# A change to a kernel

A Trainium2 kernel in raw Bass. Each change is traced through the code before it is run; then its result is given, and at the end why.

## The inputs

From the reference program:

~~~python
kernel_name = 'mk_prb_d1_jaxref_r8_69f707'
~~~

The reference program's inputs, by name, type and shape:

~~~text
L0_attn_x: float32 [16, 256, 128]
L0_attn_W: float32 [128, 128]
L0_attn_b: float32 [128]
L0_ffn_gate_w: float32 [8, 128]
L0_ffn_expert_bias: float32 [8]
L0_ffn_w_up: float32 [8, 176, 128]
L0_ffn_w_down: float32 [8, 128, 176]
L0_ffn_shared_w_up: float32 [176, 128]
L0_ffn_shared_w_down: float32 [128, 176]
~~~

## The kernel

This version passes the check below. Parts that the changes do not touch are left out, as marked.

~~~python
from contextlib import ExitStack
import concourse.bass as bass
from concourse import mybir
ALU = mybir.AluOpType
ACT = mybir.ActivationFunctionType
F32 = mybir.dt.float32
BF16 = mybir.dt.bfloat16
I32 = mybir.dt.int32
U32 = mybir.dt.uint32
P = 128
D = 128
S = 256
E = 8
HID = 176
TAIL = HID - P
NH = E * HID
KT = NH // P
Q = 2
TILES = 4
CH = TILES * P
LN_EPS = 1e-5
ATT_EPS = 1e-7
W_AT, REST_AT, B_AT, EB_AT, EARLY = 0, D, D + 64, D + 65, D + 65 + E
SUP_AT, SDOWN_AT, STAIL_AT, LATE = 0, P, P + D, P + D + D
def moe_attention_kernel(nc, x, early, late, up, down, out):
    NCH = x.shape[0]
    with ExitStack() as ctx:
        def sb(name, shape, dt=F32):
            return ctx.enter_context(nc.sbuf_tensor(name, shape, dt))
        def ps(name, shape, dt=F32):
            return ctx.enter_context(nc.psum_tensor(name, shape, dt))
        def sem(name):
            return ctx.enter_context(nc.semaphore(name))
        early_sb = sb("early_sb", [P, EARLY])
        late_sb = sb("late_sb", [P, LATE])
        upT = sb("upT", [P, NH], BF16)
        downT = sb("downT", [P, KT, D], BF16)
        W_sb = early_sb[:, W_AT:W_AT + D]
        restT = early_sb[:, REST_AT:REST_AT + 64]
        b_sb = early_sb[:, B_AT:B_AT + 1]
        ebias = early_sb[:, EB_AT:EB_AT + E]
        supT = late_sb[:, SUP_AT:SUP_AT + P]
        sdown_main = late_sb[:, SDOWN_AT:SDOWN_AT + D]
        sdown_tail = late_sb[:, STAIL_AT:STAIL_AT + D]
        ident = sb("ident", [P, P])
        ident_b = sb("ident_b", [P, P], BF16)
        dist_i = sb("dist_i", [P, 2 * P], I32)
        dist = sb("dist", [P, 2 * P])
        inv_dist = sb("inv_dist", [P, 2 * P])
        decay = sb("decay", [P, 4 * P])
        minus_half = sb("minus_half", [P, TILES])
        eps = sb("eps", [P, 1])
        std = sb("std", [P, TILES])
        unused = sb("unused", [P, 2])
        x_sb = sb("x_sb", [P, NCH, TILES, D])
        stats = sb("stats", [P, 2, TILES, 6])
        meanvar = sb("meanvar", [P, 2, TILES, 2])
        var_eps = sb("var_eps", [P, TILES])
        rstd = sb("rstd", [P, 2, TILES])
        xn = sb("xn", [P, NCH, TILES, D + 2])
        xnT = sb("xnT", [P, 4, CH])
        xnTb = sb("xnTb", [P, 4, CH], BF16)
        projT = sb("projT", [P, 2, CH])
        weighted = sb("weighted", [P, 2, Q, 2 * S])
        probs = sb("probs", [P, 2, Q, 2 * S])
        rowsum = sb("rowsum", [P, Q, 2])
        rownorm = sb("rownorm", [P, Q, 2])
        scaled = sb("scaled", [P, 2, 2, D])
        resid = sb("resid", [P, 2, TILES, D])
        final = sb("final", [P, NCH, TILES, D])
        gate_sign = sb("gate_sign", [P, 1])
        expneg = sb("expneg", [P, S])
        onep = sb("onep", [P, TILES, E])
        scores = sb("scores", [P, TILES, E])
        biased = sb("biased", [P, TILES, 2 * E])
        top8 = sb("top8", [P, TILES, E])
        pair = sb("pair", [P, TILES, E])
        marked = sb("marked", [P, TILES, 2 * E])
        hot = sb("hot", [P, TILES, E])
        gates = sb("gates", [P, 2, TILES, E])
        gated = sb("gated", [P, TILES, NH], BF16)
        hidden = sb("hidden", [P, TILES, NH], BF16)
        hiddenT = sb("hiddenT", [P, 2, TILES, KT, P], BF16)
        srelu = sb("srelu", [P, 2, CH])
        shidden = sb("shidden", [P, 2, CH])
        rest_relu = sb("rest_relu", [P, 2, S])
        rest_hidden = sb("rest_hidden", [P, 4, S])
        h_ps = ps("h_ps", [P, 3 * CH])
        dots_ps = ps("dots", [P, CH])
        small = ps("small", [P, CH])
        side = ps("side", [P, CH])
        out_ps = ps("out_ps", [P, 2 * CH])
        x_loaded = [sem(f"x_loaded{c}") for c in range(NCH)]
        x_first = [sem(f"x_first{h}") for h in range(2)]
        eps_set, std_made, first_rstd = sem("eps_set"), sem("std_made"), sem("first_rstd")
        decay_turned, decay_copied = sem("decay_turned"), sem("decay_copied")
        early_loaded, late_loaded = sem("early_loaded"), sem("late_loaded")
        up_cast, down_cast = sem("up_cast"), sem("down_cast")
        ident_step, ident_made = sem("ident_step"), sem("ident_made")
        iotas_made, ones_set, halves_set = sem("iotas_made"), sem("ones_set"), sem("halves_set")
        fillers_set, decay_step, inverse_made, decay_made = (
            sem("fillers_set"), sem("decay_step"), sem("inverse_made"), sem("decay_made"))
        stats_step, stats_ready, rstd_step, rstd_ready, xn_ready = (
            sem("stats_step"), sem("stats_ready"), sem("rstd_step"), sem("rstd_ready"), sem("xn_ready"))
        first_xn_ready, fourth_xn_ready = sem("first_xn_ready"), sem("fourth_xn_ready")
        first_half_made, first_half_taken = sem("first_half_made"), sem("first_half_taken")
        xT_made, xT_taken, xTb_ready = sem("xT_made"), sem("xT_taken"), sem("xTb_ready")
        top_found, pair_set, marks_set, hot_step = sem("top_found"), sem("pair_set"), sem("marks_set"), sem("hot_step")
        sign_step, sign_set = sem("sign_step"), sem("sign_set")
        rest_made, logits_taken, rest_taken, rest_squared = (
            sem("rest_made"), sem("logits_taken"), sem("rest_taken"), sem("rest_squared"))
        expT_made, expT_taken = sem("expT_made"), sem("expT_taken")
        proj_made, proj_taken = sem("proj_made"), sem("proj_taken")
        dots_made, dots_taken = sem("dots_made"), sem("dots_taken")
        tanh_done, exp_done, masked = sem("tanh_done"), sem("exp_done"), sem("masked")
        attn_made, attn_step, attn_taken = sem("attn_made"), sem("attn_step"), sem("attn_taken")
        attn_scaled, first_resid = sem("attn_scaled"), sem("first_resid")
        pool_squared = sem("pool_squared")
        second_scaled, second_resid = sem("second_scaled"), sem("second_resid")
        topk_step, gates_ready = sem("topk_step"), sem("gates_ready")
        h_made, h_taken, squared = sem("h_made"), sem("h_taken"), sem("squared")
        half_made, half_taken, half_squared = sem("half_made"), sem("half_taken"), sem("half_squared")
        ident_narrowed, turned, turned_taken = (
            sem("ident_narrowed"), sem("turned"), [sem(f"turned_taken{part}") for part in range(3)])
        hT_loaded = [[sem(f"hT_loaded{par}{t}") for t in range(TILES)] for par in range(2)]
        first_proj_made, first_proj_taken = sem("first_proj_made"), sem("first_proj_taken")
        second_xn_ready = sem("second_xn_ready")
        sup_made, sup_taken, sup_squared = sem("sup_made"), sem("sup_taken"), sem("sup_squared")
        out_made, sdown_made, final_ready, stored = sem("out_made"), sem("sdown_made"), sem("final_ready"), sem("stored")
        WARM = 10
        HALF = NH // 2
        PARTS = ((0, 4), (4, 8), (8, KT))
        K = 2
        MARK = 2.0 ** 127
        def wait(engine, s, value):
            if value > 0:
                engine.wait_ge(s, value)
        def exp_bank(c):
            return small[:, S:2 * S] if c else out_ps[:, CH:CH + S]
        def proj_bank(c):
            return small if c > 1 else side
        def attend_bank(c, q):
            return out_ps[:, CH:2 * CH] if c == 0 and q == 1 else side[:, :]
        LAST = NCH - 1
        def shared_bank(c):
            if c == 0:
                return out_ps[:, 0:CH]
            return (small if c == LAST else side)[:, :]
        def dots_bank(c, q):
            return out_ps[:, CH:2 * CH] if c == 0 and q == 1 else dots_ps[:, :]
        def out_bank(h):
            return out_ps[:, h * CH:h * CH + 2 * P]
        def out_at(c, t):
            if c == LAST and t == TILES - 1:
                return dots_ps[:, 0:P]
            return out_bank(t // 2)[:, (t % 2) * P:(t % 2 + 1) * P]
        def scores_at(c):
            if c > 0:
                return scores[:, :, :]
            return out_ps[:, 0:TILES * E].rearrange("p (t e) -> p t e", t=TILES)
        def turn_at(part):
            return h_ps[:, part * CH:(part + 1) * CH].bitcast(BF16)
        def squares(c, t):
            return TILES * c + t + 1 - (c > 0)
        def xns(c, t):
            return TILES * (c - 1) + t + 1 - 2 * (c > 1)
        def hT_count(c):
            return 16 * (c // 2 + 1)
        block = ctx.enter_context(nc.Block())
        @block.sync
        def _(sp):
            def load_x(c):
                sp.dma_start(x_sb[:, c, :, :].rearrange("p t d -> p (t d)"), x[c, :, :]).then_inc(x_loaded[c], 16)
            def turn(c, t):
                if c == 0 and t == TILES - 1:
                    sp.wait_ge(pool_squared, 1)
                else:
                    sp.wait_ge(squared, squares(c, t))
                wait(sp, out_made, TILES * (c - 2) + t + 1)
                sp.dma_start_transpose(hiddenT[:, c % 2, t, :, :], hidden[:, t, :]).then_inc(hT_loaded[c % 2][t], 16)
            def store_last(h):
                sp.wait_ge(final_ready, 2 * LAST + h + 1)
                sp.dma_start(out[LAST, :, 2 * h * D:(2 * h + 2) * D],
                             final[:, LAST, 2 * h:2 * h + 2, :].rearrange("p t d -> p (t d)")).then_inc(stored, 16)
            def store_tile(t):
                sp.wait_ge(final_ready, 2 * LAST + TILES - t + 1)
                sp.dma_start(out[LAST, :, t * D:(t + 1) * D], final[:, LAST, t, :]).then_inc(stored, 16)
            def store(c):
                sp.wait_ge(final_ready, 2 * (c + 1))
                sp.dma_start(out[c, :, :], final[:, c, :, :].rearrange("p t d -> p (t d)")).then_inc(stored, 16)
            sp.dma_start(x_sb[:, 0, 0:2, :].rearrange("p t d -> p (t d)"), x[0, :, 0:2 * D]).then_inc(x_first[0], 16)
            load_x(1)
            load_x(2)
            sp.dma_start(late_sb[:, :], late).then_inc(late_loaded, 16)
            for c in range(3, NCH):
                load_x(c)
            for k in range(1, NCH):
                turn(k - 1, 0)
                turn(k - 1, 1)
                turn(k - 1, 2)
                if k >= 2:
                    store(k - 2)
                turn(k - 1, 3)
            for t in range(TILES - 1):
                turn(LAST, t)
            store(LAST - 1)
            store_last(0)
            store_tile(3)
            store_tile(2)
            sp.wait_ge(stored, 16 * (NCH + 2))
        @block.gpsimd
        def _(pool):
            g = nc.gpsimd
            g.iota(dist_i[:, 0:2 * P], pattern=[[1, 2 * P]], base=0, channel_multiplier=-1).then_inc(iotas_made, 1)
            g.memset(ident[:, :], 0.0).then_inc(ident_step, 1)
            pool.wait_ge(ident_step, 1)
            g.affine_select(out=ident[:, :], in_=ident[:, :], compare_op=ALU.not_equal, fill=1.0, base=0,
                            pattern=[[-1, P]], channel_multiplier=1).then_inc(ident_made, 1)
            g.memset(minus_half[:, :], -0.5).then_inc(halves_set, 1)
            def rsqrt(c):
                wait(pool, rstd_ready, c - 1)
                pool.wait_ge(stats_ready, c + 1)
                g.tensor_scalar(var_eps[:, :], meanvar[:, c % 2, :, 1], LN_EPS, None, ALU.add).then_inc(rstd_step, 1)
                pool.wait_ge(rstd_step, c)
                if c == 1:
                    pool.wait_ge(halves_set, 1)
                if c == 2:
                    pool.wait_ge(first_xn_ready, TILES - 1)
                elif c == 3:
                    pool.wait_ge(second_xn_ready, 2)
                g.tensor_tensor(rstd[:, c % 2, :], var_eps[:, :], minus_half[:, :], ALU.pow).then_inc(rstd_ready, 1)
            def normalize(c, at=0, to=TILES):
                pool.wait_ge(rstd_ready, c)
                for t in range(at, to):
                    g.tensor_scalar(xn[:, c, t, 0:D], x_sb[:, c, t, :], meanvar[:, c % 2, t, 0:1],
                                    rstd[:, c % 2, t:t + 1], ALU.subtract, ALU.mult).then_inc(xn_ready, 1)
            def normalize_fourth():
                t = TILES - 1
                pool.wait_ge(first_rstd, 1)
                g.tensor_scalar(xn[:, 0, t, 0:D], x_sb[:, 0, t, :], meanvar[:, 0, t, 0:1],
                                rstd[:, 0, t:t + 1], ALU.subtract, ALU.mult).then_inc(fourth_xn_ready, 1)
            def make_gates(c):
                pool.wait_ge(marks_set, c + 1)
                g.tensor_scalar(hot[:, :, :], marked[:, :, 0:E], MARK, None, ALU.is_equal).then_inc(hot_step, 1)
                pool.wait_ge(hot_step, c)
                wait(pool, h_taken, TILES * (c - 1))
                g.tensor_tensor(gates[:, c % 2, :, :], hot[:, :, :], scores[:, :, :], ALU.mult).then_inc(gates_ready, 1)
            def finish_decay():
                pool.wait_ge(inverse_made, 1)
                for at in (3, 0):
                    g.affine_select(out=decay[:, at * P:(at + 1) * P], in_=decay[:, 0:P],
                                    compare_op=ALU.not_equal, fill=0.0, base=0, pattern=[[-1, P]],
                                    channel_multiplier=1).then_inc(decay_made, 1)
            def narrow(c):
                pool.wait_ge(xT_taken, c + 1)
                if c == 0:
                    pool.wait_ge(first_half_taken, 1)
                wait(pool, h_made, TILES * (c - 3))
                g.tensor_copy(xnTb[:, c % 4, :], xnT[:, c % 4, :]).then_inc(xTb_ready, 1)
            def mask(c, q):
                pool.wait_ge(exp_done, Q * c + q + 1)
                own = probs[:, c % 2, q, :].rearrange("p (n s) -> p n s", s=P)[:, 0:4:3, :]
                g.affine_select(out=own, in_=own, compare_op=ALU.not_equal, fill=0.0, base=0,
                                pattern=[[0, 2], [-1, P]], channel_multiplier=1).then_inc(masked, 1)
            def square_shared(c):
                pool.wait_ge(sup_taken, c + 1)
                wait(pool, sdown_made, c - 1)
                g.tensor_tensor(shidden[:, c % 2, :], srelu[:, c % 2, :], srelu[:, c % 2, :], ALU.mult
                                ).then_inc(sup_squared, 1)
            def add_x(c):
                pool.wait_ge(attn_scaled, c + 1)
                wait(pool, final_ready, 2 * (c - 1))
                g.tensor_tensor(resid[:, c % 2, 0:2, :], scaled[:, c % 2, :, :], x_sb[:, c, 0:2, :], ALU.add
                                ).then_inc(first_resid, 1)
            def add_second_x():
                pool.wait_ge(second_scaled, 1)
                g.tensor_tensor(resid[:, 0, 2:4, :], scaled[:, 1, :, :], x_sb[:, 0, 2:4, :], ALU.add
                                ).then_inc(second_resid, 1)
            def square_rest(c):
                pool.wait_ge(rest_taken, c + 1)
                wait(pool, sdown_made, c - 3)
                g.tensor_tensor(rest_hidden[:, c % 4, :], rest_relu[:, c % 2, :], rest_relu[:, c % 2, :], ALU.mult
                                ).then_inc(rest_squared, 1)
            def square_first_chunk_end():
                pool.wait_ge(h_taken, TILES)
                g.tensor_tensor(hidden[:, TILES - 1, :], gated[:, TILES - 1, :], gated[:, TILES - 1, :], ALU.mult
                                ).then_inc(pool_squared, 1)
            def narrow_ident():
                pool.wait_ge(ident_made, 1)
                g.tensor_copy(ident_b[:, :], ident[:, :]).then_inc(ident_narrowed, 1)
            g.memset(xn[:, :, :, D:D + 2], 1.0).then_inc(ones_set, 1)
            g.dma_start(upT[:, :], up).then_inc(up_cast, 16)
            finish_decay()
            g.dma_start(downT[:, :, :].rearrange("p k d -> p (k d)"), down).then_inc(down_cast, 16)
            normalize_fourth()
            narrow(0)
            rsqrt(1)
            normalize(1, 0, 2)
            rsqrt(2)
            normalize(2, 0, 3)
            narrow(1)
            normalize(2, 3, 4)
            mask(0, 0)
            mask(0, 1)
            square_rest(0)
            square_shared(0)
            mask(1, 0)
            make_gates(1)
            square_first_chunk_end()
            add_second_x()
            mask(1, 1)
            rsqrt(3)
            add_x(0)
            normalize(3)
            narrow(2)
            square_rest(1)
            mask(2, 0)
            make_gates(2)
            square_rest(2)
            narrow_ident()
            add_x(1)
# ... lines 322 to 343 left out
        def _(act):
            a = nc.scalar
            act.dma_start(x_sb[:, 0, 2:4, :].rearrange("p t d -> p (t d)"), x[0, :, 2 * D:4 * D]).then_inc(x_first[1], 16)
            act.dma_start(early_sb[:, :], early).then_inc(early_loaded, 16)
            def root():
                act.wait_ge(eps_set, 1)
                a.activation(unused[:, 0:1], eps[:, :], ACT.Sqrt)
                act.wait_ge(stats_ready, 1)
                a.activation(std[:, :], meanvar[:, 0, :, 1], ACT.Sqrt, bias=eps[:, :]).then_inc(std_made, 1)
                a.activation(unused[:, 1:2], eps[:, :], ACT.Exp)
            def take_xT(c):
                act.wait_ge(xT_made, c + 1)
                wait(act, sup_made, c - 3)
                wait(act, dots_made, Q * (c - 3))
                wait(act, xTb_ready, c - 3)
                if c == 0:
                    a.activation(xnT[:, 0, S:CH], dots_ps[:, 0:S], ACT.Copy).then_inc(xT_taken, 1)
                else:
                    a.activation(xnT[:, c % 4, :], small[:, :], ACT.Copy).then_inc(xT_taken, 1)
            def copy_decay():
                act.wait_ge(decay_turned, 1)
                a.activation(decay[:, 2 * P:3 * P], out_ps[:, 0:P], ACT.Copy).then_inc(decay_copied, 1)
            def exp_logits(c):
                act.wait_ge(rest_made, c + 1)
                if c == 0:
                    act.wait_ge(sign_set, 2)
                wait(act, expT_made, c)
                a.activation(expneg[:, :], small[:, 0:S], ACT.Exp, scale=gate_sign[:, :]).then_inc(logits_taken, 1)
            def relu_rest(c):
                act.wait_ge(rest_made, c + 1)
                wait(act, rest_squared, c - 1)
                a.activation(rest_relu[:, c % 2, :], small[:, 0:S], ACT.Relu).then_inc(rest_taken, 1)
            def take_pair(c):
                act.wait_ge(top_found, c + 1)
                if c == 0:
                    act.wait_ge(fillers_set, 2)
                wait(act, marks_set, c)
                a.activation(pair[:, :, 0:2], top8[:, :, 0:2], ACT.Copy).then_inc(pair_set, 1)
            def take_first_proj(half):
                act.wait_ge(early_loaded, 16)
                act.wait_ge(proj_made if half else first_proj_made, 1)
                cols = slice(half * S, (half + 1) * S)
                a.activation(projT[:, 0, cols], side[:, cols], ACT.Identity, bias=b_sb
                             ).then_inc(proj_taken if half else first_proj_taken, 1)
            def take_proj(c):
                act.wait_ge(proj_made, c + 1)
                wait(act, dots_made, Q * (c - 1))
                a.activation(projT[:, c % 2, :], proj_bank(c)[:, :], ACT.Identity, bias=b_sb).then_inc(proj_taken, 1)
            def take_tanh(c, q):
                act.wait_ge(dots_taken, Q * c + q + 1)
                a.activation(weighted[:, c % 2, q, :], weighted[:, c % 2, q, :], ACT.Tanh).then_inc(tanh_done, 1)
            def take_exp(c, q):
                act.wait_ge(tanh_done, Q * c + q + 1)
                wait(act, attn_made, Q * (c - 2) + q + 1)
                a.activation(probs[:, c % 2, q, :], weighted[:, c % 2, q, :], ACT.Exp).then_inc(exp_done, 1)
            def relu_shared(c):
                act.wait_ge(sup_made, c + 1)
                wait(act, sup_squared, c - 1)
                a.activation(srelu[:, c % 2, :], shared_bank(c), ACT.Relu).then_inc(sup_taken, 1)
            def scale_attention(c):
                act.wait_ge(attn_step, 2 * Q * c + 2)
                if c == 1:
                    act.wait_ge(second_resid, 1)
                wait(act, first_resid, c - 1)
                for t in range(2):
                    last = a.activation(scaled[:, c % 2, t, :], side[:, t * (D + 1):t * (D + 1) + D], ACT.Identity,
                                        scale=rownorm[:, 0, t:t + 1])
                last.then_inc(attn_scaled, 1)
            def scale_second():
                act.wait_ge(attn_step, 4)
                for t in range(2):
                    last = a.activation(scaled[:, 1, t, :], attend_bank(0, 1)[:, t * (D + 1):t * (D + 1) + D],
                                        ACT.Identity, scale=rownorm[:, 1, t:t + 1])
                last.then_inc(second_scaled, 1)
            def square_last():
                t = TILES - 1
                act.wait_ge(hT_loaded[(LAST - 1) % 2][t], hT_count(LAST - 1))
                act.wait_ge(half_taken, TILES)
                a.activation(hidden[:, t, 0:HALF], gated[:, t, 0:HALF], ACT.Square).then_inc(half_squared, 1)
                act.wait_ge(h_taken, TILES * NCH)
                a.activation(hidden[:, t, HALF:NH], gated[:, t, HALF:NH], ACT.Square).then_inc(squared, 1)
            def take_turned(part):
                at, to = PARTS[part]
                act.wait_ge(turned, part + 1)
                act.wait_ge(out_made, TILES * (LAST - 1))
                a.activation(hiddenT[:, LAST % 2, TILES - 1, at:to, :].rearrange("p j n -> p (j n)"),
                             turn_at(part)[:, 0:(to - at) * P], ACT.Copy).then_inc(turned_taken[part], 1)
            def square(c, t):
                act.wait_ge(h_taken, TILES * c + t + 1)
                if c >= 1:
                    act.wait_ge(hT_loaded[(c - 1) % 2][t], hT_count(c - 1))
                a.activation(hidden[:, t, :], gated[:, t, :], ACT.Square).then_inc(squared, 1)
# ... lines 436 to 505 left out
        def _(dve):
            v = nc.vector
            def set_constants():
                v.memset(eps[:, :], LN_EPS).then_inc(eps_set, 1)
                v.memset(gate_sign[:, :], 0.0).then_inc(sign_step, 1)
                v.memset(biased[:, :, E:2 * E], -MARK).then_inc(fillers_set, 1)
                v.memset(pair[:, :, 2:E], -MARK).then_inc(fillers_set, 1)
                dve.wait_ge(sign_step, 1)
                for at in (0, 64):
                    v.memset(gate_sign[at:at + E, :], -1.0).then_inc(sign_set, 1)
            def decay_distance():
                dve.wait_ge(iotas_made, 1)
                v.scalar_tensor_tensor(out=dist[:, :], in0=dist_i[:, :], scalar=-1.0, in1=dist_i[:, :],
                                       op0=ALU.mult, op1=ALU.max).then_inc(decay_step, 1)
                dve.wait_ge(decay_step, 1)
                v.tensor_scalar(inv_dist[:, :], dist[:, :], ATT_EPS, None, ALU.add).then_inc(decay_step, 1)
                dve.wait_ge(decay_step, 2)
            def decay_inverse(at, to):
                v.reciprocal(decay[:, at:to], inv_dist[:, at:to]).then_inc(inverse_made, 1)
            def norm_stats(c):
# ... lines 526 to 528 left out
                for t in order:
                    if c == 0 and t % 2 == 0:
                        dve.wait_ge(x_first[t // 2], 16)
                    v.bn_stats(stats[:, c % 2, t, :], x_sb[:, c, t, :]).then_inc(stats_step, 1)
                dve.wait_ge(stats_step, TILES * (c + 1))
                if c == 2:
# ... lines 535 to 538 left out
                for t in range(TILES):
                    last = v.bn_aggr(meanvar[:, c % 2, t, :], stats[:, c % 2, t, :])
                last.then_inc(stats_ready, 1)
            def normalize_first():
                dve.wait_ge(std_made, 1)
                v.reciprocal(rstd[:, 0, :], std[:, :]).then_inc(first_rstd, 1)
                dve.wait_ge(first_rstd, 1)
                for t in range(TILES - 1):
                    v.tensor_scalar(xn[:, 0, t, 0:D], x_sb[:, 0, t, :], meanvar[:, 0, t, 0:1],
                                    rstd[:, 0, t:t + 1], ALU.subtract, ALU.mult).then_inc(first_xn_ready, 1)
            def normalize_second(t):
                dve.wait_ge(rstd_ready, 1)
                v.tensor_scalar(xn[:, 1, t, 0:D], x_sb[:, 1, t, :], meanvar[:, 1, t, 0:1],
                                rstd[:, 1, t:t + 1], ALU.subtract, ALU.mult).then_inc(second_xn_ready, 1)
            def take_first_half():
                dve.wait_ge(first_half_made, 1)
                v.tensor_copy(xnT[:, 0, 0:S], small[:, 0:S]).then_inc(first_half_taken, 1)
            def then(c, k):
                dve.wait_ge(topk_step, K * c + k)
            def route_one(c):
                dve.wait_ge(expT_made, c + 1)
                v.tensor_scalar(onep[:, :, :].rearrange("p (h i) e -> p i h e", h=2),
                                exp_bank(c).rearrange("p (i h n) -> p i h n", i=2, h=2)[:, :, :, 0:E],
                                1.0, None, ALU.add).then_inc(expT_taken, 1)
            def route_scores(c):
                dve.wait_ge(expT_taken, c + 1)
                wait(dve, gates_ready, c)
                if c == 0:
                    dve.wait_ge(decay_copied, 1)
                v.reciprocal(scores_at(c), onep[:, :, :]).then_inc(topk_step, 1)
            def route_bias(c):
                if c == 0:
                    dve.wait_ge(early_loaded, 16)
                then(c, 1)
                bias = ebias.rearrange("p (a e) -> p a e", a=1).to_broadcast([P, TILES, E])
                if c == 0:
                    dve.wait_ge(fillers_set, 2)
                v.tensor_tensor(biased[:, :, 0:E], scores_at(c), bias, ALU.add).then_inc(topk_step, 1)
            def route_top(c):
                then(c, 2)
                wait(dve, pair_set, c)
                for t in range(TILES):
                    last = v.max(top8[:, t, :], biased[:, t, 0:E])
                last.then_inc(top_found, 1)
            def route_mark(c):
                dve.wait_ge(pair_set, c + 1)
                wait(dve, hot_step, c - 1)
                for t in range(TILES):
                    last = v.match_replace(marked[:, t, 0:E + 6], pair[:, t, :], biased[:, t, 0:E + 6], MARK)
                last.then_inc(marks_set, 1)
            def route_gates_first():
                dve.wait_ge(marks_set, 1)
                v.scalar_tensor_tensor(out=gates[:, 0, :, :], in0=marked[:, :, 0:E], scalar=MARK, in1=scores_at(0),
                                       op0=ALU.is_equal, op1=ALU.mult).then_inc(gates_ready, 1)
            def weigh(c, q):
                if c == 0 and q == 0:
                    dve.wait_ge(decay_made, 2)
                    dve.wait_ge(decay_copied, 1)
                dve.wait_ge(dots_made, Q * c + q + 1)
                wait(dve, exp_done, Q * (c - 2) + q + 1)
                v.tensor_tensor(weighted[:, c % 2, q, :], dots_bank(c, q), decay[:, :], ALU.mult
                                ).then_inc(dots_taken, 1)
            def gate(c, t):
                dve.wait_ge(h_made, TILES * c + t + 1)
                if t == 0:
                    dve.wait_ge(gates_ready, c + 1)
                if c == 1 and t == TILES - 1:
                    dve.wait_ge(pool_squared, 1)
                elif c >= 1:
                    dve.wait_ge(squared, squares(c - 1, t))
                share = gates[:, c % 2, t, :].rearrange("p (e a) -> p e a", a=1).to_broadcast([P, E, HID])
                v.scalar_tensor_tensor(out=gated[:, t, :].rearrange("p (e h) -> p e h", e=E),
                                       in0=h_ps[:, 0:NH].rearrange("p (e h) -> p e h", e=E), scalar=0.0, in1=share,
                                       op0=ALU.max, op1=ALU.mult).then_inc(h_taken, 1)
            def gate_halves(t):
                dve.wait_ge(squared, squares(LAST - 1, t))
                for half in range(2):
# ... lines 616 to 623 left out
                    v.scalar_tensor_tensor(out=gated[:, t, cols].rearrange("p (e h) -> p e h", e=E // 2),
                                           in0=h_ps[:, cols].rearrange("p (e h) -> p e h", e=E // 2), scalar=0.0,
                                           in1=share, op0=ALU.max, op1=ALU.mult
                                           ).then_inc(h_taken if half else half_taken, 1)
            def attend_sums(c, q):
                dve.wait_ge(attn_made, Q * c + q + 1)
                if q == 0:
                    wait(dve, attn_scaled, c)
                sums = attend_bank(c, q)[:, 0:2 * (D + 1)].rearrange("p (t n) -> p t n", t=2)[:, :, D]
                v.tensor_scalar(rowsum[:, q, :], sums, ATT_EPS, None, ALU.add).then_inc(attn_step, 1)
            def attend_norm(c, q):
                dve.wait_ge(attn_step, 2 * (Q * c + q) + 1)
                v.reciprocal(rownorm[:, q, :], rowsum[:, q, :]).then_inc(attn_step, 1)
            def attend(c):
                dve.wait_ge(attn_step, 2 * (Q * c + 1) + 2)
                for t in range(2):
                    last = v.scalar_tensor_tensor(
                        out=resid[:, c % 2, 2 + t, :], in0=attend_bank(c, 1)[:, t * (D + 1):t * (D + 1) + D],
                        scalar=rownorm[:, 1, t:t + 1], in1=x_sb[:, c, 2 + t, :],
                        op0=ALU.mult, op1=ALU.add)
                last.then_inc(attn_taken, 1)
            def finish(c, h):
# ... lines 646 to 657 left out
                v.tensor_tensor(final[:, c, 2 * h:2 * h + 2, :], out_bank(h).rearrange("p (t d) -> p t d", t=2),
                                resid[:, c % 2, 2 * h:2 * h + 2, :], ALU.add).then_inc(final_ready, 1)
            def finish_tile(t):
                dve.wait_ge(out_made, TILES * LAST + (TILES if t == 2 else TILES - 1))
                dve.wait_ge(attn_taken, LAST)
                v.tensor_tensor(final[:, LAST, t, :], out_at(LAST, t), resid[:, LAST % 2, t, :], ALU.add
                                ).then_inc(final_ready, 1)
            set_constants()
# ... lines 666 to 722 left out
                attend_norm(c, 0)
                if g < NCH:
                    norm_stats(g)
                gate(c, 1)
                route_one(f)
                route_scores(f)
                attend_sums(c, 1)
                route_bias(f)
                attend_norm(c, 1)
                attend(c)
                finish(o, 0)
                route_top(f)
                gate(c, 2)
                weigh(f, 0)
                route_mark(f)
                gate(c, 3)
                finish(o, 1)
                weigh(f, 1)
            gate_halves(0)
            attend_sums(LAST, 0)
            attend_norm(LAST, 0)
            gate_halves(1)
            finish(LAST - 1, 0)
            gate_halves(2)
            finish(LAST - 1, 1)
            gate_halves(3)
            at, to = PARTS[1]
            dve.wait_ge(turned, 2)
            dve.wait_ge(out_made, TILES * (LAST - 1))
            v.tensor_copy(hiddenT[:, LAST % 2, TILES - 1, at:to, :].rearrange("p j n -> p (j n)"),
                          turn_at(1)[:, 0:(to - at) * P]).then_inc(turned_taken[1], 1)
            attend_sums(LAST, 1)
            attend_norm(LAST, 1)
            finish(LAST, 0)
            attend(LAST)
            finish_tile(3)
            finish_tile(2)
        @block.tensor
        def _(pe):
            t_ = nc.tensor
            def transpose_x(c):
                if c == 0:
                    pe.wait_ge(ident_made, 1)
                if c == 1:
                    pe.wait_ge(rest_taken, 1)
                elif c == 2:
                    pe.wait_ge(expT_taken, 2)
                elif c > 2:
                    pe.wait_ge(proj_taken, c)
                for t in range(TILES):
                    if c == 0 and t < TILES - 1:
                        pe.wait_ge(first_xn_ready, t + 1)
                    elif c == 0:
                        pe.wait_ge(fourth_xn_ready, 1)
                    else:
                        pe.wait_ge(second_xn_ready, t - 1) if c == 1 and t > 1 else pe.wait_ge(xn_ready, xns(c, t))
                    bank, at = (dots_ps, t * P - S) if c == 0 and t >= 2 else (small, t * P)
                    last = t_.transpose(bank[:, at:at + P], xn[:, c, t, 0:D], ident[:, :])
                    if c == 0 and t == 1:
                        last.then_inc(first_half_made, 1)
                last.then_inc(xT_made, 1)
            def turn_decay():
                pe.wait_ge(inverse_made, 3)
                t_.transpose(out_ps[:, 0:P], decay[:, P:2 * P], ident[:, :]).then_inc(decay_turned, 1)
            def rest(c):
                if c == 0:
                    pe.wait_ge(early_loaded, 16)
                    pe.wait_ge(first_half_taken, 1)
                for h in range(2):
                    if c > 0 or h == 1:
                        pe.wait_ge(xT_taken, c + 1)
                    last = t_.matmul(small[64 * h:64 * h + 64, 0:S], restT, xnT[:, c % 4, h * S:(h + 1) * S],
                                     start=True, stop=True)
                last.then_inc(rest_made, 1)
            def transpose_exp(c):
                pe.wait_ge(logits_taken, c + 1)
                if c > 0:
                    pe.wait_ge(rest_taken, c + 1)
                for i in range(2):
                    last = t_.transpose(exp_bank(c)[:, i * P:(i + 1) * P], expneg[:, i * P:(i + 1) * P], ident[:, :])
                last.then_inc(expT_made, 1)
            def project_first(half):
                pe.wait_ge(early_loaded, 16)
                if half:
                    pe.wait_ge(xT_taken, 1)
                else:
                    pe.wait_ge(first_half_taken, 1)
                cols = slice(half * S, (half + 1) * S)
                t_.matmul(side[:, cols], W_sb, xnT[:, 0, cols], start=True, stop=True
                          ).then_inc(proj_made if half else first_proj_made, 1)
            def project(c):
                if c == 1:
                    pe.wait_ge(proj_taken, 1)
                    pe.wait_ge(xT_taken, 2)
                elif c > 1:
                    pe.wait_ge(expT_taken, c + 1)
                t_.matmul(proj_bank(c)[:, :], W_sb, xnT[:, c % 4, :], start=True, stop=True).then_inc(proj_made, 1)
            def dots(c, q):
                if c == 0 and q == 0:
                    pe.wait_ge(first_proj_taken, 1)
                else:
                    pe.wait_ge(proj_taken, c + 1)
                if c == 0 and q == 1:
                    pe.wait_ge(expT_taken, 1)
                if c == 1 and q == 0:
                    pe.wait_ge(dots_taken, 1)
                elif c > 0:
                    pe.wait_ge(dots_taken, Q * c + q)
                for k in range(2):
                    at = q * S + k * P
                    last = t_.matmul(dots_bank(c, q)[:, k * S:(k + 1) * S], xnT[:, c % 4, at:at + P],
                                     projT[:, c % 2, q * S:(q + 1) * S], start=True, stop=True)
                last.then_inc(dots_made, 1)
            def attend(c, q):
                pe.wait_ge(masked, Q * c + q + 1)
                if c == 0 and q == 0:
                    pe.wait_ge(ones_set, 1)
                if q == 0:
                    if c == 0:
                        pe.wait_ge(proj_taken, 2)
                    elif c == 1:
                        pe.wait_ge(attn_scaled, 1)
                    else:
                        pe.wait_ge(sup_taken, c)
                elif c == 0:
                    pe.wait_ge(dots_taken, 2)
                else:
                    pe.wait_ge(attn_scaled, c + 1)
                for t in range(2):
                    for k in range(2):
                        last = t_.matmul(attend_bank(c, q)[:, t * (D + 1):(t + 1) * (D + 1)],
                                         probs[:, c % 2, q, k * S + t * P:k * S + (t + 1) * P],
                                         xn[:, c, 2 * q + k, 0:D + 1], start=(k == 0), stop=(k == 1))
                last.then_inc(attn_made, 1)
            def shared_main(c):
                if c == 0:
                    pe.wait_ge(late_loaded, 16)
                    pe.wait_ge(gates_ready, 1)
                if c == LAST:
                    pe.wait_ge(proj_taken, c + 1)
                elif c > 0:
                    pe.wait_ge(attn_taken, c)
                t_.matmul(shared_bank(c), supT, xnT[:, c % 4, :], start=True, stop=True).then_inc(sup_made, 1)
            def up_tile(c, t):
                if c == 0 and t == 0:
                    pe.wait_ge(up_cast, 16)
                if t == 0:
                    pe.wait_ge(xTb_ready, c + 1)
                wait(pe, h_taken, TILES * c + t)
                for at in range(0, NH, CH):
                    to = min(at + CH, NH)
                    last = t_.matmul(h_ps[:, at:to], xnTb[:, c % 4, t * P:(t + 1) * P], upT[:, at:to],
                                     start=True, stop=True)
                last.then_inc(h_made, 1)
            def up_by_bank(t):
                if t == 0:
                    pe.wait_ge(xTb_ready, NCH)
                for bank, at in enumerate(range(0, NH, CH)):
                    to = min(at + CH, NH)
                    if bank == 0 and t > 0:
                        pe.wait_ge(half_taken, t)
                    if bank == 1 or t == 0:
                        pe.wait_ge(h_taken, TILES * LAST + t)
                    made = t_.matmul(h_ps[:, at:to], xnTb[:, LAST % 4, t * P:(t + 1) * P], upT[:, at:to],
                                     start=True, stop=True)
                    if bank == 1:
                        made.then_inc(half_made, 1)
                    elif bank == 2:
                        made.then_inc(h_made, 1)
            def shared_down_rest(c):
                pe.wait_ge(rest_squared, c + 1)
                if c == LAST:
                    pe.wait_ge(dots_taken, Q * NCH)
                if c == 0:
                    pe.wait_ge(second_scaled, 1)
                else:
                    pe.wait_ge(final_ready, 2 * c)
                for i in range(2):
                    for h in range(2):
                        rows = slice(64 * h, 64 * h + 64)
                        t_.matmul(out_at(c, 2 * h + i), rest_hidden[rows, c % 4, i * P:(i + 1) * P],
                                  sdown_tail[rows, :], start=((i == 0 and (h == 1 or c == LAST)) or (c == LAST and h == 1)), stop=False, skip_group_check=True)
            def shared_down_main(c):
                pe.wait_ge(sup_squared, c + 1)
                for t in range(TILES):
                    last = t_.matmul(out_at(c, t), shidden[:, c % 2, t * P:(t + 1) * P], sdown_main,
                                     start=False, stop=(t < 2 and c < LAST), skip_group_check=True)
                last.then_inc(sdown_made, 1)
            def down_tile(c, t):
                if c == 0 and t == 0:
                    pe.wait_ge(down_cast, 16)
                    pe.wait_ge(sup_taken, 1)
                if t == 0:
                    wait(pe, final_ready, 2 * c - 1)
                pe.wait_ge(hT_loaded[c % 2][t], hT_count(c))
                for j in range(KT):
                    last = t_.matmul(out_at(c, t), hiddenT[:, c % 2, t, j, :], downT[:, j, :],
                                     start=(t == 0 and j == 0 and c < LAST),
                                     stop=((t >= 2 or c == LAST) and j == KT - 1), skip_group_check=True)
                last.then_inc(out_made, 1)
            def turn_last():
                pe.wait_ge(ident_narrowed, 1)
                for part, (at, to) in enumerate(PARTS):
                    if part == 0:
                        pe.wait_ge(half_squared, 1)
                        pe.wait_ge(half_taken, TILES)
                    if part == 1:
                        pe.wait_ge(squared, squares(LAST, TILES - 1))
                    for j in range(at, to):
                        last = t_.transpose(turn_at(part)[:, (j - at) * P:(j - at + 1) * P],
                                            hidden[:, TILES - 1, j * P:(j + 1) * P], ident_b[:, :])
                    last.then_inc(turned, 1)
            def down_last():
                t = TILES - 1
                for part, (at, to) in enumerate(PARTS):
                    pe.wait_ge(turned_taken[part], 1)
                    for j in range(at, to):
                        last = t_.matmul(out_at(LAST, t), hiddenT[:, LAST % 2, t, j, :], downT[:, j, :],
                                         start=False, stop=(j == KT - 1), skip_group_check=True)
                last.then_inc(out_made, 1)
            def warm_up():
                pe.wait_ge(ident_made, 1)
                for _ in range(WARM):
                    t_.matmul(out_ps[:, 0:P], ident[:, :], ident[:, :], start=True, stop=True)
            warm_up()
            turn_decay()
            transpose_x(0)
            project_first(0)
            rest(0)
            transpose_exp(0)
            dots(0, 0)
            project_first(1)
            up_tile(0, 0)
            transpose_x(1)
            dots(0, 1)
            rest(1)
            project(1)
            up_tile(0, 1)
            transpose_exp(1)
            shared_main(0)
            dots(1, 0)
            up_tile(0, 2)
            attend(0, 0)
            dots(1, 1)
            transpose_x(2)
            up_tile(0, 3)
            attend(0, 1)
            down_tile(0, 0)
            rest(2)
            up_tile(1, 0)
            attend(1, 0)
            down_tile(0, 1)
            shared_down_rest(0)
            transpose_exp(2)
            up_tile(1, 1)
            shared_down_main(0)
            project(2)
            attend(1, 1)
            up_tile(1, 2)
            dots(2, 0)
            down_tile(0, 2)
            down_tile(0, 3)
            up_tile(1, 3)
            transpose_x(3)
            dots(2, 1)
            shared_main(1)
            down_tile(1, 0)
            down_tile(1, 1)
            for k in range(3, NCH):
                f, c, o = k, k - 1, k - 2
                up_tile(c, 0)
                attend(c, 0)
                shared_down_rest(o)
                rest(f)
                up_tile(c, 1)
                shared_down_main(o)
                down_tile(o, 2)
                transpose_exp(f)
                attend(c, 1)
                project(f)
                up_tile(c, 2)
                shared_main(c)
                dots(f, 0)
                down_tile(o, 3)
                up_tile(c, 3)
                if f + 1 < NCH:
                    transpose_x(f + 1)
                dots(f, 1)
                down_tile(c, 0)
                down_tile(c, 1)
            c, o = LAST, LAST - 1
            up_by_bank(0)
            attend(c, 0)
            shared_main(c)
            up_by_bank(1)
            shared_down_rest(o)
            shared_down_main(o)
            up_by_bank(2)
            attend(c, 1)
            down_tile(o, 2)
            down_tile(o, 3)
            up_by_bank(3)
            shared_down_rest(c)
            shared_down_main(c)
            down_tile(c, 0)
            turn_last()
            down_tile(c, 1)
            down_last()
            down_tile(c, 2)
def kernel(**inputs):
    import numpy as _np
    import concourse.bacc as _bacc
    from concourse import mybir as _mybir
    from concourse.bass_utils import run_bass_kernel_spmd as _run
    get = {n: _np.asarray(a) for n, a in inputs.items()}
    f32 = _np.float32
    x = get["L0_attn_x"]
    NB = x.shape[0]
    NCH = NB // Q
# ... lines 1042 to 1047 left out
    early[:, B_AT] = get["L0_attn_b"]
    early[:, EB_AT:EB_AT + E] = get["L0_ffn_expert_bias"][None, :]
    late = _np.zeros((P, LATE), f32)
    late[:, SUP_AT:SUP_AT + P] = shared_up[:, 0:P]
# ... lines 1052 to 1059 left out
    for name, a in (("x", x_in), ("early", early), ("late", late), ("up", up), ("down", down)):
        a = _np.ascontiguousarray(a)
        arrays[f"in_{name}"] = a
        args.append(nc.dram_tensor(f"in_{name}", a.shape, _mybir.dt.from_np(a.dtype), kind="ExternalInput").ap())
    args.append(nc.dram_tensor("out_y", (NCH, P, TILES * D), _mybir.dt.float32, kind="ExternalOutput").ap())
# ... lines 1065 to 1069 left out
~~~

## The check

Each version is built for the chip and then run in the instruction-level simulator with its race detector on. The run must end, and the outputs must be finite and agree with the reference within bounds. A version can fail by a data race, a semaphore race, a deadlock, NaN or inf, wrong values, a read of memory that it has not written, or a refusal by the build. The simulator fills memory that was never written with NaN and refuses most reads of bytes that still belong to an earlier tile. The race detector takes semaphore waits and drains, with what follows from them, as order. Queue order serves between TensorE's matmuls and transposes, except in the row-tile case below; on another engine it does not order a compute instruction's write after an earlier compute instruction's read, whatever the distance. It also counts as data races, when nothing orders them, two engines on one PSUM bank and 32-partition quadrant, reads included; two matmuls from different row tiles of one tiling mode into one bank and quadrant; and two Pool instructions in which different Q7 cores both read or both write the same 16 partitions, the cores being counted from each operand's start partition. A wait on an engine's compute instruction covers its earlier compute instructions. Most reads of SBUF or PSUM bytes last written under another tensor's name are refused, padding included.

## Change 1, to the kernel above

~~~diff
--- before.py
+++ after.py
@@ -56,6 +56,7 @@
         stats = sb("stats", [P, 2, TILES, 6])
         meanvar = sb("meanvar", [P, 2, TILES, 2])
         var_eps = sb("var_eps", [P, TILES])
+        neg_mean = sb("neg_mean", [P, 2, TILES])
         rstd = sb("rstd", [P, 2, TILES])
         xn = sb("xn", [P, NCH, TILES, D + 2])
         xnT = sb("xnT", [P, 4, CH])
@@ -220,8 +221,11 @@
             def rsqrt(c):
                 wait(pool, rstd_ready, c - 1)
                 pool.wait_ge(stats_ready, c + 1)
-                g.tensor_scalar(var_eps[:, :], meanvar[:, c % 2, :, 1], LN_EPS, None, ALU.add).then_inc(rstd_step, 1)
-                pool.wait_ge(rstd_step, c)
+                g.tensor_scalar(var_eps[:, :], meanvar[:, c % 2, :, 1], LN_EPS, 1.0, ALU.add, ALU.mult
+                                ).then_inc(rstd_step, 1)
+                g.tensor_scalar(neg_mean[:, c % 2, :], meanvar[:, c % 2, :, 0], -1.0, 0.0, ALU.mult, ALU.add
+                                ).then_inc(rstd_step, 1)
+                pool.wait_ge(rstd_step, 2 * c)
                 if c == 1:
                     pool.wait_ge(halves_set, 1)
                 if c == 2:
@@ -232,8 +236,8 @@
             def normalize(c, at=0, to=TILES):
                 pool.wait_ge(rstd_ready, c)
                 for t in range(at, to):
-                    g.tensor_scalar(xn[:, c, t, 0:D], x_sb[:, c, t, :], meanvar[:, c % 2, t, 0:1],
-                                    rstd[:, c % 2, t:t + 1], ALU.subtract, ALU.mult).then_inc(xn_ready, 1)
+                    g.tensor_scalar(xn[:, c, t, 0:D], x_sb[:, c, t, :], neg_mean[:, c % 2, t:t + 1],
+                                    rstd[:, c % 2, t:t + 1], ALU.add, ALU.mult).then_inc(xn_ready, 1)
             def normalize_fourth():
                 t = TILES - 1
                 pool.wait_ge(first_rstd, 1)
@@ -949,9 +953,9 @@
             transpose_x(0)
             project_first(0)
             rest(0)
+            project_first(1)
             transpose_exp(0)
             dots(0, 0)
-            project_first(1)
             up_tile(0, 0)
             transpose_x(1)
             dots(0, 1)
~~~

### Trace

1. The diff, in order.
 - Allocation: `neg_mean`, [128, 2, 4] fp32, is new.
 - `rsqrt`: the `var_eps` add gains a multiply by 1.0. A second Pool instruction writes `neg_mean[:, c % 2, :]` from the means in `meanvar`. The wait on `rstd_step` goes from `c` to `2 * c`.
 - `normalize`: scalar `meanvar[:, c % 2, t, 0:1]` with subtract becomes `neg_mean[:, c % 2, t:t + 1]` with add.
 - TensorE order: `project_first(1)` moves ahead of `transpose_exp(0)` and `dots(0, 0)`. It reads `W_sb` and `xnT[:, 0, 256:512]` and writes `side[:, 256:512]`.

2. Allocation: 2 * 4 * 4 = 32 bytes per partition, which is small growth. The name has one writer, `rsqrt`, and one printed reader, `normalize`.

3. `rsqrt` counts: each call now adds 2 to `rstd_step`. With c = 1 the wait is 2, with c = 2 it is 4, with c = 3 it is 6, and the last call waits 2 * LAST. All increments come from Pool, and each wait needs everything issued so far, so no partial set can meet it. Both operands of `pow` are covered: `var_eps` by this wait, `minus_half` by `halves_set`.

4. Is `neg_mean` written before the first read? `rsqrt(1)` writes slot 1 and waits for it before the `pow` that raises `rstd_ready` to 1. `normalize(1, 0, 2)` starts with `pool.wait_ge(rstd_ready, c)`, c = 1. The write is complete by then. For c = 2, slot 0 is written under the same chain.

5. Can a slot be overwritten while it is still read? `rsqrt(3)` writes slot 1, last read by `normalize(1, 0, 2)`. It first does `wait(pool, rstd_ready, c - 1)`, that is 2, raised by the `pow` of `rsqrt(2)`, which Pool issues after `normalize(1, 0, 2)`. A wait on that instruction covers the earlier ones. A later call c waits for the `pow` of c - 1, printed after `normalize(2, ...)` for c = 4. The calls beyond 3 sit in left-out lines.

6. `meanvar` reuse by VectorE: the new read sits before `rstd_ready`, hence earlier than the old reads in `normalize`. Any wait that covered those covers it. `stats_ready >= c + 1` orders the read after the `bn_aggr` instructions. The guard lines in `norm_stats` are left out and not altered.

7. Operands and arithmetic: all are SBUF fp32, start at partition 0, and carry two operations, as the old `normalize` did. x + (-mean) equals x - mean in fp32, and 1.0 and 0.0 leave values alone. Values stand. `normalize_fourth` and `normalize_second` still use `meanvar`.

8. TensorE move, deadlock: `project_first(1)` waits for `early_loaded` 16 and `xT_taken` 1. `rest(0)`, just before it, already needs `xT_taken` 1 through its h = 1 pass. Nothing later on TensorE is required, so no cycle arises there.

9. TensorE move, bank: `side` is [128, 512] fp32, 2 KiB, one bank. `project_first(0)` writes columns 0 to 255 and raises `first_proj_made`. ScalarE then runs `take_first_proj(0)`: `a.activation(projT[:, 0, cols], side[:, cols], ...)`, raising `first_proj_taken`. Is that read finished before the matmul writes columns 256 to 511? In the old order `dots(0, 0)` came first with `pe.wait_ge(first_proj_taken, 1)`, which closed it. In the new order that wait comes after the write.

10. Do other waits stand in? Before the moved matmul TensorE has waited on `first_half_taken` (VectorE, before the projection is even read), `early_loaded`, and `xT_taken` 1. The last is raised by `take_xT(0)` on ScalarE, which needs only `xT_made`, raised at the end of `transpose_x(0)`, before `project_first(0)` is issued. It covers the `side` read only if ScalarE issues `take_first_proj(0)` ahead of `take_xT(0)`. ScalarE's call order is in left-out lines. The data order points the other way: `xT_made` precedes `first_proj_made` on TensorE. `logits_taken`, waited in `transpose_exp(0)`, now also follows the write.

11. Disjoint columns do not help: the Trainium skill's PSUM page says TensorE writing and ScalarE reading one bank and 32-partition quadrant at once collide, whichever columns they touch. The matmul writes all four quadrants and the activation reads all four.

12. Weighing: the Pool rewrite closes, its riskiest access being the reuse of `neg_mean` slots, held by `rstd_ready`. The moved `project_first(1)` loses the printed wait on `first_proj_taken` between it and ScalarE's read of `side`. The forecast is a PSUM bank race, subject to the unseen ScalarE order; no other fault is expected to come before it.

Verdict before the run: it fails with a data race (chance of passing: 10 in 100).

### Result

The version failed with a data race.

~~~text
PsumBankConflict: PSUM bank conflict (core 0): Activation READ(side) and the earlier PE WRITE(side) both use PSUM bank 5, partitions 0-31, and nothing orders them: the earlier instruction is PE instruction #19 and engine Activation is only synchronized with PE instructions through #16.
Prior Instruction I-1387 :  PE Matmult wait:S[xT_taken]>=1 out=[dt.float32@side_set+256:[[512, 128], [1, 256]]] in=[dt.float32@xnT_set+256:[[2048, 128], [1, 256]], dt.float32@early_sb_set:[[201, 128], [1, 128]]] start_tensor_calc=True stop_tensor_calc=True tile_size=(128, 128) tile_position=(0, 0)  update:S[proj_made]++1
Current Instruction I-434 : ACT Activation wait:S[first_proj_made]>=1 out=[dt.float32@projT_set:[[1024, 128], [1, 256]]] in=[dt.float32@side_set:[[512, 128], [1, 256]], dt.float32@early_sb_set+192:[[201, 128], [1, 1]], 1, 0] func=ActivationFunctionType.Identity  update:S[first_proj_taken]++1
~~~

## Trying a fix

Steps 9 to 11 found this: PE #19 is `project_first(1)` writing `side+256`, and the Activation read is `take_first_proj(0)`, synchronized only through PE #16. The moved matmul must itself wait for `first_proj_taken`; a wait there keeps the new order.

~~~diff
--- before.py
+++ after.py
@@ -810,4 +810,5 @@
                 if half:
                     pe.wait_ge(xT_taken, 1)
+                    pe.wait_ge(first_proj_taken, 1)
                 else:
                     pe.wait_ge(first_half_taken, 1)
~~~

`first_proj_taken` rises once, after the read of `side[:, 0:256]`, so the matmul follows it. Its producer needs `first_proj_made`, raised earlier on TensorE, and the read's synchronization only through PE #16 makes a cycle unlikely. Later writes to `side` keep their waits, and the Pool counts balance. What remains is an order in left-out lines that leaned on the old place of `proj_made` or on `rstd_step`. Chance of passing: 91 in 100.

The patched version passed the check.

The run confirms that the added wait removes the conflict and that the build and the ScalarE order allow it; the patched version was not run on a chip. The patch cures the fault with no more order than the shared bank requires, and keeps the Pool rewrite and the new TensorE order. It gives up the overlap of the second projection matmul with `take_first_proj(0)`. The Pool rewrite was not tested alone.

## Why change 1 failed

Two engines may use one PSUM bank and quadrant only in an order set by waits or drains, a rule of the check. Before the change, `pe.wait_ge(first_proj_taken, 1)` in `dots(0, 0)` kept the ScalarE read ahead of `project_first(1)`. The fault could also show on a chip (not run): the Trainium skill's PSUM page says that such an overlap raises `PSUM_COLLISION` and that colliding readers mostly get wrong data.

The trace in hindsight. Steps 9 to 11 decided it. Step 10 left ScalarE's call order open, as those lines are left out; the message settles it, since it lists a write that waited for `xT_taken` as earlier than the read, so `take_xT(0)` came ahead of `take_first_proj(0)`. The patched version keeps the Pool edits of steps 2 to 7, and its run raised no objection to them. Step 5 still rests partly on left-out calls of `rsqrt` for chunks beyond 3, and step 6 on the left-out guard in `norm_stats`.

To carry over. When a TensorE call is moved ahead of another, list the waits of the calls it passes, and check whether one of them kept its PSUM write behind another engine's access to the same bank and quadrant, even at other columns.
